# A change to a kernel

A Trainium2 kernel in raw Bass. Each change is traced through the code before it is run; then its result is given, and at the end why.

## The reference

~~~python
import numpy as np
import jax
import jax.numpy as jnp
def _softmax(x, axis=-1):
    return jax.nn.softmax(x, axis=axis)
def _gelu(x):
    return jax.nn.gelu(x, approximate=True)
def _silu(x):
    return jax.nn.silu(x)
def _sigmoid(x):
    return jax.nn.sigmoid(x)
def _layernorm(x, axis=-1, eps=1e-05):
    m = jnp.mean(x, axis=axis, keepdims=True)
    v = jnp.var(x, axis=axis, keepdims=True)
    return (x - m) / jnp.sqrt(v + eps)
def _scatter_add(tgt, idx, src, axis=0):
    return tgt.at[idx].add(src)
def _segment_sum(src, seg, n):
    return jax.ops.segment_sum(src, seg, n)
kernel_name = 'mk_adj_preln_d1_adj_r2_30725a'
def setup_inputs(seed: int=0):
    np.random.seed(seed)
    _w = jnp.asarray
    def _rec_inputs():
        import jax
        import jax.numpy as jnp
        _gk = jax.random.key(seed)
        x = -0.0005207 + 1.001 * jax.random.normal(jax.random.fold_in(_gk, 1), (8192, 128), jnp.float32)
        _a = jax.random.bernoulli(jax.random.fold_in(_gk, 2), 0.00195312, (8192, 8192))
        _a = jnp.logical_or(_a, jnp.swapaxes(_a, -1, -2))
        _a = jnp.logical_or(_a, jnp.eye(8192, dtype=bool))
        _af = _a.astype(jnp.float32)
        _af = _af * jax.random.uniform(jax.random.fold_in(_gk, 3), (8192, 8192), jnp.float32, 0.05, 1)
        adj = _af
        return (x, adj)
    x, adj = _rec_inputs()
    def _L0_gnn_setup():
        import jax, jax.numpy as jnp
        import numpy as np
        ALPHA = 0.1
        N, F = (8192, 128)
        key = jax.random.key(seed)
        k1, k2, k3 = jax.random.split(key, 3)
        x = jax.random.normal(k1, (N, F), dtype=jnp.float32)
        adj = jax.random.uniform(k2, (N, N), dtype=jnp.float32)
        h = jax.random.normal(k3, (N, F), dtype=jnp.float32)
        return {'x': x, 'adj': adj, 'h': h}
    _L0_gnn_all = _L0_gnn_setup()
    _L0_gnn_in = {k: v for k, v in _L0_gnn_all.items() if k in ('h',)}
    del _L0_gnn_all
    return {'x': x, 'adj': adj, 'L0_gnn_h': _L0_gnn_in['h']}
def reference(x, adj, L0_gnn_h):
    import jax
    import jax.numpy as jnp
    def _L0_gnn_ref(x, adj, h):
        import jax, jax.numpy as jnp
        import numpy as np
        ALPHA = 0.1
        N, F = (8192, 128)
        return (1.0 - ALPHA) * (adj @ x) + ALPHA * h
    h = jnp.maximum(_layernorm(x, axis=-1), 0.0)
    x = x + _L0_gnn_ref(h, adj, L0_gnn_h)
    return x
_drawn_inputs = setup_inputs
def setup_inputs(seed=0):
    import zlib
    import numpy as np
    out = dict(_drawn_inputs(seed))
    spreads = {}
    factors = {'L0_gnn_h': 3.787}
    for name, (base, spread) in spreads.items():
        noise = np.random.default_rng([zlib.crc32(name.encode()), seed]).standard_normal(out[name].shape)
        drawn = base * np.exp(spread * noise) if base else spread * noise
        out[name] = jnp.asarray(drawn.astype(out[name].dtype))
    for name, factor in factors.items():
        out[name] = (out[name] * factor).astype(out[name].dtype)
    return out
~~~

## The kernel

This version passes the check below.

~~~python
from contextlib import ExitStack
import concourse.bass as bass
from concourse import mybir
N, F = 8192, 128
P = 128
BLOCKS = N // P
SEG = 512
CHUNKS = N // SEG
QUAD = 4
PIECE = QUAD * SEG
ALPHA = 0.1
EPS = 1e-5
WIDE = 8
QUADS = WIDE // QUAD
WIDE_PIECES = BLOCKS * QUADS
TALL_PIECES = BLOCKS // QUAD
PIECES = WIDE_PIECES + (CHUNKS - WIDE) * TALL_PIECES
NATIVE = QUADS
RAW_SLOTS, SPLIT_SLOTS = 6, 3
EARLY, EARLY_LOW = 24, 6
PARTS = {_q: 2 for _q in range(EARLY)}
LOW_PARTS = {_q: 2 for _q in range(EARLY_LOW)}
PART = PIECE // 2
UNIT = 4
UNITS = BLOCKS // UNIT
X_RING, H_RING = 6, 4
GROUPS = [(0, 1), (1, UNIT)] + [(_b, _b + UNIT) for _b in range(UNIT, BLOCKS, UNIT)]
LOAD_X_AT = {4: 1}
STATS_AT, AGGREGATE_AT, SHIFT_AT = {3: list(range(UNIT, 2 * UNIT))}, {3: 2}, {4: 2}
SCALE_AT, HIGH_H_AT, LOW_H_AT = {5: (1, 0), 6: (1, 1)}, {6: 1}, {7: 1}
for _u in range(2, UNITS):
    _d = UNIT * QUADS * _u - 11
    LOAD_X_AT[_d] = _u
    for _k in range(UNIT):
        STATS_AT[_d + _k] = [_u * UNIT + _k]
    AGGREGATE_AT[_d + 4] = SHIFT_AT[_d + 5] = _u + 1
    SCALE_AT[_d + 7], SCALE_AT[_d + 8] = (_u, 0), (_u, 1)
    HIGH_H_AT[_d + 9] = LOW_H_AT[_d + 10] = _u
FINISH = [(0, WIDE_PIECES), (1, WIDE_PIECES + 3)]
for _j in range(1, CHUNKS - WIDE):
    FINISH.append((WIDE + _j - 1, WIDE_PIECES + TALL_PIECES * _j + 1))
    if _j + 1 < WIDE:
        FINISH.append((_j + 1, WIDE_PIECES + TALL_PIECES * _j + 8))
FINISH.append((CHUNKS - 1, PIECES))
FINISH_AT = {at: n for n, (_, at) in enumerate(FINISH)}
TURN_OF = {c: n for n, (c, _) in enumerate(FINISH)}
RES_RING = 8
RES_LOAD_AT, RES_SUM_AT = {}, {}
for _n, (_, _at) in enumerate(FINISH):
    RES_LOAD_AT[44 + 10 * _n if _n < RES_RING else _at - 9] = _n
    RES_SUM_AT[45 + 10 * _n if _n < RES_RING else _at - 8] = _n
WARM_UP = 15
def parts(q):
    n = PARTS.get(q, 1)
    width = PIECE // n
    return [(i, slice(i * width, (i + 1) * width)) for i in range(n)]
def split_through(q, i=None):
    own = PARTS.get(q, 1) if i is None else i + 1
    return sum(PARTS.get(k, 1) for k in range(NATIVE, q)) + own
def low_parts(q):
    n = LOW_PARTS.get(q, 1)
    width = PIECE // n
    return [(i, slice(i * width, (i + 1) * width)) for i in range(n)]
def low_through(q, i=None):
    own = LOW_PARTS.get(q, 1) if i is None else i + 1
    return sum(LOW_PARTS.get(k, 1) for k in range(NATIVE, q)) + own
def part_of(q, seg):
    return seg * PARTS.get(q, 1) // QUAD
def low_part_of(q, seg):
    return seg * LOW_PARTS.get(q, 1) // QUAD
def pieces_of_chunk(c):
    if c < WIDE:
        return WIDE_PIECES - QUADS + c // QUAD + 1
    return WIDE_PIECES + (c - WIDE + 1) * TALL_PIECES
def build(nc, x, adj_early, adj_wide, adj_tall, res, out):
    fp32, fp32r, bf16 = mybir.dt.float32, mybir.dt.float32r, mybir.dt.bfloat16
    ALU = mybir.AluOpType
    ACT = mybir.ActivationFunctionType
    ctx = ExitStack()
    with ctx:
        def sb(name, shape, dt=fp32):
            return ctx.enter_context(nc.sbuf_tensor(name, shape, dt))
        def sem(name):
            return ctx.enter_context(nc.semaphore(name))
        h_hi = sb("h_hi", [P, BLOCKS, F], fp32r)
        h_lo = sb("h_lo", [P, BLOCKS, F], fp32r)
        raw = sb("raw", [P, RAW_SLOTS, PIECE])
        a_hi = sb("a_hi", [P, SPLIT_SLOTS, PIECE], fp32r)
        a_lo = sb("a_lo", [P, SPLIT_SLOTS, PIECE], fp32r)
        x_sb = sb("x_sb", [P, X_RING * UNIT, F])
        h_full = sb("h_full", [P, H_RING * UNIT, F])
        res_sb = sb("res_sb", [P, 2, SEG])
        residual = sb("residual", [P, RES_RING, SEG])
        finished = sb("finished", [P, 2, SEG])
        stats = sb("stats", [P, BLOCKS, 6])
        mean_var = sb("mean_var", [P, BLOCKS, 2])
        var_eps = sb("var_eps", [P, BLOCKS])
        exponent = sb("exponent", [P, UNIT])
        rstd = sb("rstd", [P, BLOCKS])
        shift = sb("shift", [P, BLOCKS])
        warm = sb("warm", [P, SEG // 2], bf16)
        acc = ctx.enter_context(nc.psum_tensor("acc", [P, WIDE, SEG], fp32))
        x_landed = [sem(f"x_landed{n}") for n in range(UNITS + 1)]
        part_landed = [[sem(f"part_landed{s}_{i}") for i in range(2)] for s in range(RAW_SLOTS)]
        raw_landed = [sem(f"raw_landed{s}") for s in range(RAW_SLOTS)]
        res_landed = sem("res_landed")
        stored = [sem(f"stored{s}") for s in range(2)]
        warm_ready = sem("warm_ready")
        exponent_ready = sem("exponent_ready")
        stats_ready = sem("stats_ready")
        mean_var_ready = sem("mean_var_ready")
        var_eps_ready = sem("var_eps_ready")
        rstd_ready = sem("rstd_ready")
        positive_ready = sem("positive_ready")
        scale_ready = sem("scale_ready")
        first_h_ready = sem("first_h_ready")
        h_full_ready = sem("h_full_ready")
        h_hi_ready = sem("h_hi_ready")
        h_lo_ready = sem("h_lo_ready")
        hi_ready = sem("hi_ready")
        lo_ready = sem("lo_ready")
        piece_used = sem("piece_used")
        residual_ready = sem("residual_ready")
        finished_ready = sem("finished_ready")
        def landed_turn(q):
            return sum(1 for k in range(q % RAW_SLOTS, q + 1, RAW_SLOTS) if (k in PARTS) == (q in PARTS))
        def wait_landed(engine, q, i):
            if q in PARTS:
                engine.wait_ge(part_landed[q % RAW_SLOTS][i], 16 * landed_turn(q))
            else:
                engine.wait_ge(raw_landed[q % RAW_SLOTS], 16 * landed_turn(q))
        def in_x(k):
            return k % (X_RING * UNIT)
        def in_h(k):
            return k % (H_RING * UNIT)
        block = ctx.enter_context(nc.Block())
        @block.sync
        def _(sp):
            def load_x(n, a, b):
                if a >= X_RING * UNIT:
                    sp.wait_ge(h_full_ready, a // UNIT - X_RING + 1)
                sp.dma_start(x_sb[:, in_x(a):in_x(a) + b - a, :], x[:, a:b, :]).then_inc(x_landed[n], 16)
            def load_piece(q):
                if q >= RAW_SLOTS + NATIVE:
                    sp.wait_ge(lo_ready, low_through(q - RAW_SLOTS))
                elif q >= RAW_SLOTS:
                    sp.wait_ge(piece_used, q - RAW_SLOTS + 1)
                for i, cols in parts(q):
                    if q in PARTS:
                        source = adj_early[q, i, :, :]
                    elif q < WIDE_PIECES:
                        source = adj_wide[q - EARLY, :, :]
                    else:
                        source = adj_tall[q - WIDE_PIECES, :, :]
                    landed = part_landed[q % RAW_SLOTS][i] if q in PARTS else raw_landed[q % RAW_SLOTS]
                    sp.dma_start(raw[:, q % RAW_SLOTS, cols], source).then_inc(landed, 16)
            def load_residual(n):
                if n:
                    sp.wait_ge(residual_ready, n)
                sp.dma_start(res_sb[:, :, :], res[FINISH[n][0], :, :, :]).then_inc(res_landed, 16)
            def store(n):
                sp.wait_ge(finished_ready, n + 1)
                sp.dma_start(out[FINISH[n][0], :, :], finished[:, n % 2, :]).then_inc(stored[n % 2], 16)
            load_x(0, 0, 1)
            load_piece(0)
            load_x(1, 1, UNIT)
            for q in range(1, PIECES):
                if q in LOAD_X_AT:
                    u = LOAD_X_AT[q]
                    load_x(u + 1, u * UNIT, (u + 1) * UNIT)
                load_piece(q)
                if q in RES_LOAD_AT:
                    load_residual(RES_LOAD_AT[q])
                if q - RAW_SLOTS - 1 in FINISH_AT:
                    store(FINISH_AT[q - RAW_SLOTS - 1])
            last = len(FINISH) - 1
            sp.wait_ge(finished_ready, last + 1)
            sp.dma_start(out[FINISH[last][0], :, 0:SEG // 2],
                         finished[:, last % 2, 0:SEG // 2]).then_inc(stored[last % 2], 16)
            sp.wait_ge(finished_ready, last + 2)
            sp.dma_start(out[FINISH[last][0], :, SEG // 2:SEG],
                         finished[:, last % 2, SEG // 2:SEG]).then_inc(stored[last % 2], 16)
            sp.wait_ge(stored[(last + 1) % 2], 16 * ((last + 1) // 2))
            sp.wait_ge(stored[last % 2], 16 * (last // 2 + 2))
        @block.gpsimd
        def _(pool):
            nc.gpsimd.memset(warm[:, :], 0.0).then_inc(warm_ready, 1)
            nc.gpsimd.memset(exponent[:, :], -0.5).then_inc(exponent_ready, 1)
            pool.wait_ge(exponent_ready, 1)
            for g, (a, b) in enumerate(GROUPS):
                pool.wait_ge(var_eps_ready, g + 1)
                nc.gpsimd.tensor_tensor(rstd[:, a:b], var_eps[:, a:b], exponent[:, 0:b - a],
                                        ALU.pow).then_inc(rstd_ready, 1)
        @block.scalar
        def _(act):
            def scale_h(blocks):
                for k in blocks:
                    last = nc.scalar.activation(h_full[:, in_h(k), :], x_sb[:, in_x(k), :], ACT.Relu,
                                                bias=shift[:, k:k + 1], scale=rstd[:, k:k + 1])
                return last
            def high_h(u):
                act.wait_ge(h_full_ready, u + 1)
                a, at = u * UNIT, in_h(u * UNIT)
                nc.scalar.activation(h_hi[:, a:a + UNIT, :], h_full[:, at:at + UNIT, :],
                                     ACT.Copy).then_inc(h_hi_ready, 1)
            def scale_unit(u, half):
                a = u * UNIT + 2 * half
                if half == 0:
                    g = next(g for g, (first, end) in enumerate(GROUPS) if first <= a < end)
                    act.wait_ge(scale_ready, g)
                    if u >= H_RING:
                        act.wait_ge(h_lo_ready, u - H_RING + 1)
                last = scale_h(range(a, a + 2))
                if half == 1:
                    last.then_inc(h_full_ready, 1)
            act.wait_ge(scale_ready, 1)
            scale_h(range(1, UNIT)).then_inc(h_full_ready, 1)
            act.wait_ge(first_h_ready, 1)
            high_h(0)
            for q in range(NATIVE, PIECES):
                for i, cols in parts(q):
                    wait_landed(act, q, i)
                    if i == 0 and q >= NATIVE + SPLIT_SLOTS:
                        act.wait_ge(piece_used, q - SPLIT_SLOTS + 1)
                    nc.scalar.activation(a_hi[:, q % SPLIT_SLOTS, cols], raw[:, q % RAW_SLOTS, cols],
                                         ACT.Copy).then_inc(hi_ready, 1)
                if q in SCALE_AT:
                    scale_unit(*SCALE_AT[q])
                if q in HIGH_H_AT:
                    high_h(HIGH_H_AT[q])
        @block.vector
        def _(dve):
            def statistics(k):
                return nc.vector.bn_stats(stats[:, k, :], x_sb[:, in_x(k), :])
            def wait_x(k):
                if k % UNIT == 0 and k:
                    dve.wait_ge(x_landed[k // UNIT + 1], 16)
            def aggregate(g):
                a, b = GROUPS[g]
                dve.wait_ge(stats_ready, g + 1)
                for k in range(a, b):
                    last = nc.vector.bn_aggr(mean_var[:, k, :], stats[:, k, :])
                last.then_inc(mean_var_ready, 1)
                dve.wait_ge(mean_var_ready, g + 1)
                nc.vector.tensor_scalar(var_eps[:, a:b], mean_var[:, a:b, 1], EPS, None,
                                        ALU.add).then_inc(var_eps_ready, 1)
            def make_shift(g):
                a, b = GROUPS[g]
                dve.wait_ge(rstd_ready, g + 1)
                nc.vector.scalar_tensor_tensor(out=shift[:, a:b], in0=mean_var[:, a:b, 0], scalar=-1.0,
                                               in1=rstd[:, a:b], op0=ALU.mult,
                                               op1=ALU.mult).then_inc(scale_ready, 1)
            def low_h(u):
                a, at = u * UNIT, in_h(u * UNIT)
                dve.wait_ge(h_hi_ready, u + 1)
                nc.vector.tensor_tensor(h_lo[:, a:a + UNIT, :], h_full[:, at:at + UNIT, :],
                                        h_hi[:, a:a + UNIT, :].bitcast(fp32), ALU.subtract).then_inc(h_lo_ready, 1)
            def low_a(q):
                for i, cols in low_parts(q):
                    dve.wait_ge(hi_ready, split_through(q, i if q in LOW_PARTS else None))
                    if i == 0 and q >= NATIVE + SPLIT_SLOTS:
                        dve.wait_ge(piece_used, q - SPLIT_SLOTS + 1)
                    nc.vector.tensor_tensor(a_lo[:, q % SPLIT_SLOTS, cols], raw[:, q % RAW_SLOTS, cols],
                                            a_hi[:, q % SPLIT_SLOTS, cols].bitcast(fp32),
                                            ALU.subtract).then_inc(lo_ready, 1)
            def add_residual(n):
                dve.wait_ge(res_landed, 16 * (n + 1))
                if n >= RES_RING:
                    dve.wait_ge(finished_ready, n - RES_RING + 1)
                nc.vector.scalar_tensor_tensor(out=residual[:, n % RES_RING, :], in0=res_sb[:, 1, :], scalar=ALPHA,
                                               in1=res_sb[:, 0, :], op0=ALU.mult,
                                               op1=ALU.add).then_inc(residual_ready, 1)
            def finish(n, cols):
                c = FINISH[n][0]
                if cols.start == 0:
                    dve.wait_ge(residual_ready, n + 1)
                    dve.wait_ge(piece_used, pieces_of_chunk(c))
                    if n >= 2:
                        dve.wait_ge(stored[n % 2], 16 * (n // 2))
                nc.vector.scalar_tensor_tensor(out=finished[:, n % 2, cols], in0=acc[:, c % WIDE, cols],
                                               scalar=1.0 - ALPHA, in1=residual[:, n % RES_RING, cols],
                                               op0=ALU.mult, op1=ALU.add).then_inc(finished_ready, 1)
            dve.wait_ge(x_landed[0], 16)
            statistics(0).then_inc(stats_ready, 1)
            aggregate(0)
            nc.vector.tensor_scalar(x_sb[:, 0, :], x_sb[:, 0, :], mean_var[:, 0, 0:1], 0.0, ALU.subtract,
                                    ALU.max).then_inc(positive_ready, 1)
            dve.wait_ge(positive_ready, 1)
            dve.wait_ge(rstd_ready, 1)
            nc.vector.tensor_scalar(h_full[:, 0, :], x_sb[:, 0, :], rstd[:, 0:1], None,
                                    ALU.mult).then_inc(first_h_ready, 1)
            dve.wait_ge(x_landed[1], 16)
            for k in range(1, UNIT):
                last = statistics(k)
            last.then_inc(stats_ready, 1)
            aggregate(1)
            make_shift(1)
            low_h(0)
            for q in range(NATIVE, PIECES):
                low_a(q)
                for k in STATS_AT.get(q, []):
                    wait_x(k)
                    last = statistics(k)
                    if any(k == end - 1 for _, end in GROUPS):
                        last.then_inc(stats_ready, 1)
                if q in AGGREGATE_AT:
                    aggregate(AGGREGATE_AT[q])
                if q in SHIFT_AT:
                    make_shift(SHIFT_AT[q])
                if q in LOW_H_AT:
                    low_h(LOW_H_AT[q])
                if q in FINISH_AT:
                    finish(FINISH_AT[q], slice(0, SEG))
                if q in RES_SUM_AT:
                    add_residual(RES_SUM_AT[q])
            last = len(FINISH) - 1
            finish(last, slice(0, SEG // 2))
            finish(last, slice(SEG // 2, SEG))
        @block.tensor
        def _(pe):
            pe.wait_ge(warm_ready, 1)
            for _ in range(WARM_UP):
                nc.tensor.matmul(acc[:, WIDE - 1, 0:SEG // 2], warm[:, 0:P], warm[:, :], start=True, stop=True)
            pe.wait_ge(first_h_ready, 1)
            for q in range(NATIVE):
                for j in range(QUAD):
                    wait_landed(pe, q, part_of(q, j))
                    last = nc.tensor.matmul(acc[:, q * QUAD + j, :], h_full[:, 0, :],
                                            raw[:, q, j * SEG:(j + 1) * SEG], start=True, stop=False)
                last.then_inc(piece_used, 1)
            for q in range(NATIVE, WIDE_PIECES):
                k, quad, slot = q // QUADS, q % QUADS, q % SPLIT_SLOTS
                fresh = quad == 0 and (k == 1 or k % UNIT == 0)
                if fresh:
                    pe.wait_ge(h_hi_ready, k // UNIT + 1)
                for j in range(QUAD):
                    cols = slice(j * SEG, (j + 1) * SEG)
                    pe.wait_ge(hi_ready, split_through(q, part_of(q, j)))
                    nc.tensor.matmul(acc[:, quad * QUAD + j, :], h_hi[:, k, :], a_hi[:, slot, cols],
                                     start=False, stop=False)
                if fresh:
                    pe.wait_ge(h_lo_ready, k // UNIT + 1)
                for j in range(QUAD):
                    cols = slice(j * SEG, (j + 1) * SEG)
                    nc.tensor.matmul(acc[:, quad * QUAD + j, :], h_lo[:, k, :], a_hi[:, slot, cols],
                                     start=False, stop=False)
                for j in range(QUAD):
                    cols = slice(j * SEG, (j + 1) * SEG)
                    pe.wait_ge(lo_ready, low_through(q, low_part_of(q, j)))
                    last = nc.tensor.matmul(acc[:, quad * QUAD + j, :], h_hi[:, k, :], a_lo[:, slot, cols],
                                            start=False, stop=(k == BLOCKS - 1))
                last.then_inc(piece_used, 1)
            for q in range(WIDE_PIECES, PIECES):
                c, p = WIDE + (q - WIDE_PIECES) // TALL_PIECES, (q - WIDE_PIECES) % TALL_PIECES
                slot, bank = q % SPLIT_SLOTS, acc[:, c % WIDE, :]
                if p == 0:
                    pe.wait_ge(finished_ready, TURN_OF[c % WIDE] + 1)
                pe.wait_ge(hi_ready, split_through(q))
                for b in range(QUAD):
                    k, cols = p * QUAD + b, slice(b * SEG, (b + 1) * SEG)
                    nc.tensor.matmul(bank, h_hi[:, k, :], a_hi[:, slot, cols], start=(k == 0), stop=False)
                    nc.tensor.matmul(bank, h_lo[:, k, :], a_hi[:, slot, cols], start=False, stop=False)
                pe.wait_ge(lo_ready, low_through(q))
                for b in range(QUAD):
                    k, cols = p * QUAD + b, slice(b * SEG, (b + 1) * SEG)
                    last = nc.tensor.matmul(bank, h_hi[:, k, :], a_lo[:, slot, cols], start=False,
                                            stop=(k == BLOCKS - 1))
                last.then_inc(piece_used, 1)
def kernel(x, adj, L0_gnn_h):
    import numpy as np
    import concourse.bacc as bacc
    from concourse.bass_utils import run_bass_kernel_spmd
    x, adj, h0 = np.asarray(x), np.asarray(adj), np.asarray(L0_gnn_h)
    wide = WIDE * SEG
    adj_wide = np.ascontiguousarray(
        adj[:wide].reshape(QUADS, QUAD, SEG, BLOCKS, P).transpose(3, 0, 4, 1, 2)
    ).reshape(WIDE_PIECES, P, PIECE)
    adj_early = np.ascontiguousarray(adj_wide[:EARLY].reshape(EARLY, P, 2, PART).transpose(0, 2, 1, 3))
    adj_tall = np.ascontiguousarray(
        adj[wide:].reshape(CHUNKS - WIDE, SEG, TALL_PIECES, QUAD, P).transpose(0, 2, 4, 3, 1)
    ).reshape(PIECES - WIDE_PIECES, P, PIECE)
    x_t = x.reshape(CHUNKS, SEG, F).transpose(0, 2, 1)
    h0_t = h0.reshape(CHUNKS, SEG, F).transpose(0, 2, 1)
    arrays = {
        "x_dram": np.ascontiguousarray(x.reshape(BLOCKS, P, F).transpose(1, 0, 2)),
        "early_dram": adj_early,
        "wide_dram": np.ascontiguousarray(adj_wide[EARLY:]),
        "tall_dram": adj_tall,
        "res_dram": np.ascontiguousarray(np.stack([x_t, h0_t], axis=2)),
    }
    nc = bacc.Bacc("TRN2", target_bir_lowering=False, num_devices=1)
    ins = [nc.dram_tensor(name, a.shape, mybir.dt.from_np(a.dtype), kind="ExternalInput").ap()
           for name, a in arrays.items()]
    out = nc.dram_tensor("out_dram", (CHUNKS, F, SEG), mybir.dt.float32, kind="ExternalOutput").ap()
    build(nc, *ins, out)
    result = run_bass_kernel_spmd(nc, [arrays], core_ids=[0]).results[0]["out_dram"]
    return np.ascontiguousarray(result.reshape(CHUNKS, F, SEG).transpose(0, 2, 1)).reshape(N, F)
~~~

## The check

Each version is built for the chip and then run in the instruction-level simulator with its race detector on. The run must end, and the outputs must be finite and agree with the reference within bounds. A version can fail by a data race, a semaphore race, a deadlock, NaN or inf, wrong values, a read of memory that it has not written, or a refusal by the build. The simulator fills memory that was never written with NaN and refuses most reads of bytes that still belong to an earlier tile.

## Change 1, to the kernel above

~~~diff
--- before.py
+++ after.py
@@ -122,6 +122,7 @@
         piece_used = sem("piece_used")
         residual_ready = sem("residual_ready")
         finished_ready = sem("finished_ready")
+        first_half_summed = sem("first_half_summed")
         def landed_turn(q):
             return sum(1 for k in range(q % RAW_SLOTS, q + 1, RAW_SLOTS) if (k in PARTS) == (q in PARTS))
         def wait_landed(engine, q, i):
@@ -274,7 +275,11 @@
                 c = FINISH[n][0]
                 if cols.start == 0:
                     dve.wait_ge(residual_ready, n + 1)
+                if cols.stop < SEG:
+                    dve.wait_ge(first_half_summed, 1)
+                else:
                     dve.wait_ge(piece_used, pieces_of_chunk(c))
+                if cols.start == 0:
                     if n >= 2:
                         dve.wait_ge(stored[n % 2], 16 * (n // 2))
                 nc.vector.scalar_tensor_tensor(out=finished[:, n % 2, cols], in0=acc[:, c % WIDE, cols],
@@ -361,11 +366,20 @@
                     nc.tensor.matmul(bank, h_hi[:, k, :], a_hi[:, slot, cols], start=(k == 0), stop=False)
                     nc.tensor.matmul(bank, h_lo[:, k, :], a_hi[:, slot, cols], start=False, stop=False)
                 pe.wait_ge(lo_ready, low_through(q))
+                if q < PIECES - 1:
+                    for b in range(QUAD):
+                        k, cols = p * QUAD + b, slice(b * SEG, (b + 1) * SEG)
+                        last = nc.tensor.matmul(bank, h_hi[:, k, :], a_lo[:, slot, cols], start=False,
+                                                stop=(k == BLOCKS - 1))
+                    last.then_inc(piece_used, 1)
+            q, slot, bank = PIECES - 1, (PIECES - 1) % SPLIT_SLOTS, acc[:, (CHUNKS - 1) % WIDE, :]
+            for half, done in ((slice(0, SEG // 2), first_half_summed), (slice(SEG // 2, SEG), piece_used)):
                 for b in range(QUAD):
-                    k, cols = p * QUAD + b, slice(b * SEG, (b + 1) * SEG)
-                    last = nc.tensor.matmul(bank, h_hi[:, k, :], a_lo[:, slot, cols], start=False,
-                                            stop=(k == BLOCKS - 1))
-                last.then_inc(piece_used, 1)
+                    k = BLOCKS - QUAD + b
+                    cols = slice(b * SEG + half.start, b * SEG + half.stop)
+                    last = nc.tensor.matmul(bank[:, half], h_hi[:, k, :], a_lo[:, slot, cols], start=False,
+                                            stop=(k == BLOCKS - 1 and half.stop == SEG))
+                last.then_inc(done, 1)
 def kernel(x, adj, L0_gnn_h):
     import numpy as np
     import concourse.bacc as bacc
~~~

### Trace

1. The diff, in order.
 - Hunk 1: new semaphore `first_half_summed`.
 - Hunk 2, `finish`: the accumulator wait now depends on `cols.stop`. A call ending below `SEG` waits on `first_half_summed`, and any other waits on `piece_used`. The `stored` wait keeps its condition `cols.start == 0`.
 - Hunk 3, tensor engine: the low-part matmuls of tall pieces run inside the loop only for `q < PIECES - 1`. The last piece's low matmuls follow the loop in two column halves of bank 7. The first half increments `first_half_summed` and the second `piece_used`.

2. Semaphore budget. The semaphores number 17 in `x_landed`, 12 in `part_landed`, 6 in `raw_landed`, 1 in `res_landed`, 2 in `stored` and 17 other single ones, making 55. The new one makes 56, against the 256 that the Trainium skill's overview gives per core. This closes.

3. Constants for the last piece. `WIDE_PIECES` is 64*2 = 128, `TALL_PIECES` is 16, and `PIECES` is 128 + 8*16 = 256. For q = 255, c = 8 + 127//16 = 15, p = 15, slot = 255 % 3 = 0, and the bank is 15 % 8 = 7. The added line computes `(CHUNKS - 1) % WIDE` = 7 and slot 0, the same values. `k = BLOCKS - QUAD + b` gives 60 to 63, equal to p*4 + b.

4. Are the columns right? For b = 0 the first half reads `a_lo` columns 0:256 and the second 256:512. For b = 3 they are 1536:1792 and 1792:2048. The outputs are `bank[:, 0:256]` and `bank[:, 256:512]`. Each of the 512 outputs gets four low products, as before. Moving width 256 and output width 256 match. The operands stay fp32r, with SBUF inputs and a PSUM output, so the new matmuls are of the same legal form.

5. Does the last piece lose a wait? `pe.wait_ge(lo_ready, low_through(q))` stands before the new `if q < PIECES - 1`, so it still runs for q = 255. `hi_ready` was waited on before the high products. The writers of `a_hi`, `a_lo`, `h_hi` and `h_lo` are therefore ordered before both halves.

6. Accumulation flags. All halves use `start=False`, and the only `start=True` in chunk 15 is k = 0 of piece 240. Nothing clears the bits of bank 7 between the halves, so each half adds onto its partial sum. `stop=True` is set only for the second half's k = 63. The first half is thus read before a stop. The Trainium skill's PSUM page says `last_mm` has no observable effect on hardware and that a synchronised read of a partial sum is allowed. The arithmetic closes.

7. Counts on `piece_used`. Two native pieces, 126 wide pieces and tall pieces 128 to 254 give 255 increments, and the second half gives the 256th. `pieces_of_chunk(15)` is 128 + 8*16 = 256. Other finishes call with `slice(0, SEG)`: `cols.stop` is 512, so the `else` branch keeps their old wait. For n = 0, c = 0, it is 128 - 2 + 0 + 1 = 127, as before. `act` and `dve` wait at most for q - 3 + 1 = 253 at q = 255. No count moves.

8. Deadlock? `finish(last, slice(0, 256))` waits on `residual_ready` for 16, then `first_half_summed` 1, then `stored[1]` 16*(15//2) = 112, which are the stores of turns 1, 3, ..., 13. None waits on the final finish: the vector queue has issued `low_a(255)` earlier and the tensor engine needs only that. The store at `FINISH_AT[q - 7]` for turn 14 has at = 128 + 16*7 + 1 = 241, reached at q = 248. The sync engine's last waits are `finished_ready` 16 and 17, met by the two halves. No cycle exists.

9. Does the single `first_half_summed` increment meet a different wait? It has one increment, on the b = 3 matmul of the first half, and one wait at 1. The skill's TensorE page has matmuls completing in program order, so all four first-half matmuls and the earlier high products are complete. The semaphore use closes.

10. What may overlap now? After `last.then_inc(first_half_summed, 1)` the tensor queue goes straight to `nc.tensor.matmul(bank[:, 256:512], ...)` for b = 0 to 3. There is no wait between the halves. On the vector queue the satisfied wait releases `in0=acc[:, 7, 0:256]`. The bytes are disjoint: the read covers bytes 0 to 1023 of the bank in each partition, and the writes cover bytes 1024 to 2047.

11. Are disjoint bytes enough? Each bank is 2 KiB per partition, which is exactly 512 fp32 values, so both halves are one bank. Both accesses span 128 partitions and therefore all four quadrants. The skill's PSUM page states that a TensorE write and a VectorE access on the same bank and quadrant at the same time raise `PSUM_COLLISION`, disjoint columns included, and that the hardware does not arbitrate.

12. Does some other line serialise them? The vector read needs `first_half_summed`, `residual_ready` and `stored[1]`. The first is the newest event; the residual of turn 15 is summed at q = 256 - 8 = 248, and the store of turn 13 was issued well before. So the read becomes ready almost when the second-half matmuls start. Four fp32r matmuls of 256 columns outlast a semaphore hop. Nothing makes the tensor engine await `finished_ready` 16, and nothing makes the first vector read await `piece_used` 256. In the old code the first half waited on `piece_used` 256, so no bank 7 matmul remained.

13. Remaining places. The second finish waits on `piece_used` 256 and reads after all writes. `finished[:, 1, 0:256]` and `finished[:, 1, 256:512]` are disjoint, and the reuse guard on `stored[1]` ran in the first call. Earlier banks are still guarded by `finished_ready, TURN_OF[c % WIDE] + 1` at p = 0.

14. Weighing. Values, counts, legality and progress all trace clean. A fault remains: the vector read of bank 7 columns 0:256 is unordered with tensor writes to columns 256:512 of the same bank, and the issue order makes them overlap on practically every schedule. The check counts a PSUM bank conflict among data races. Some doubt remains only over whether the detector compares banks or bytes. The forecast is a data race reported on bank 7.

Verdict before the run: it fails with a data race (chance of passing: 12 in 100).

### Result

The version failed with a data race.

~~~text
PsumBankConflict: PSUM bank conflict (core 0): DVE READ(acc) and the earlier PE WRITE(acc) both use PSUM bank 7, partitions 0-31, and nothing orders them: the earlier instruction is PE instruction #3075 and engine DVE is only synchronized with PE instructions through #3071.
Prior Instruction I-7171 :  PE Matmult out=[dt.float32@acc_set+3840:[[4096, 128], [1, 256]]] in=[dt.float32r@a_lo_set+1792:[[6144, 128], [1, 256]], dt.float32r@h_hi_set+8064:[[8192, 128], [1, 128]]] start_tensor_calc=False stop_tensor_calc=True tile_size=(128, 128) tile_position=(0, 0)  update:S[piece_used]++1
Current Instruction I-2778 : DVE TensorScalarPtr wait:S[stored1]>=112 out=[dt.float32@finished_set+512:[[1024, 128], [1, 256]]] in=[dt.float32@acc_set+3584:[[4096, 128], [1, 256]], 0.9, dt.float32@residual_set+3584:[[4096, 128], [1, 256]]] op0=AluOpType.mult reverse0=False op1=AluOpType.add reverse1=False apply_transpose=False is_tensor_scalar_addr=False is_scalar_tensor_tensor=True is_tensor_tensor_scan=False negate_second_output=False  update:S[finished_ready]++1
~~~

## Trying a fix

Steps 10 to 12 found this: DVE I-2778 reads `acc`+3584, while PE #3075 (I-7171) writes +3840, both bank 7, and DVE is synchronized only through #3071. The halves need separate banks from k = 0; bank 0 is free by then, and a wait would end the overlap.

~~~diff
--- before.py
+++ after.py
@@ -283,5 +283,6 @@
                     if n >= 2:
                         dve.wait_ge(stored[n % 2], 16 * (n // 2))
-                nc.vector.scalar_tensor_tensor(out=finished[:, n % 2, cols], in0=acc[:, c % WIDE, cols],
+                bank = 0 if cols.start else c % WIDE
+                nc.vector.scalar_tensor_tensor(out=finished[:, n % 2, cols], in0=acc[:, bank, cols],
                                                scalar=1.0 - ALPHA, in1=residual[:, n % RES_RING, cols],
                                                op0=ALU.mult, op1=ALU.add).then_inc(finished_ready, 1)
@@ -358,26 +359,35 @@
             for q in range(WIDE_PIECES, PIECES):
                 c, p = WIDE + (q - WIDE_PIECES) // TALL_PIECES, (q - WIDE_PIECES) % TALL_PIECES
-                slot, bank = q % SPLIT_SLOTS, acc[:, c % WIDE, :]
+                slot, sums = q % SPLIT_SLOTS, [(c % WIDE, 0, SEG)]
+                if c == CHUNKS - 1:
+                    sums = [(c % WIDE, 0, SEG // 2), (0, SEG // 2, SEG)]
                 if p == 0:
                     pe.wait_ge(finished_ready, TURN_OF[c % WIDE] + 1)
                 pe.wait_ge(hi_ready, split_through(q))
                 for b in range(QUAD):
-                    k, cols = p * QUAD + b, slice(b * SEG, (b + 1) * SEG)
-                    nc.tensor.matmul(bank, h_hi[:, k, :], a_hi[:, slot, cols], start=(k == 0), stop=False)
-                    nc.tensor.matmul(bank, h_lo[:, k, :], a_hi[:, slot, cols], start=False, stop=False)
+                    k = p * QUAD + b
+                    for bank, first, end in sums:
+                        cols = slice(b * SEG + first, b * SEG + end)
+                        nc.tensor.matmul(acc[:, bank, first:end], h_hi[:, k, :], a_hi[:, slot, cols],
+                                         start=(k == 0), stop=False)
+                        nc.tensor.matmul(acc[:, bank, first:end], h_lo[:, k, :], a_hi[:, slot, cols],
+                                         start=False, stop=False)
                 pe.wait_ge(lo_ready, low_through(q))
                 if q < PIECES - 1:
                     for b in range(QUAD):
-                        k, cols = p * QUAD + b, slice(b * SEG, (b + 1) * SEG)
-                        last = nc.tensor.matmul(bank, h_hi[:, k, :], a_lo[:, slot, cols], start=False,
-                                                stop=(k == BLOCKS - 1))
+                        k = p * QUAD + b
+                        for bank, first, end in sums:
+                            cols = slice(b * SEG + first, b * SEG + end)
+                            last = nc.tensor.matmul(acc[:, bank, first:end], h_hi[:, k, :], a_lo[:, slot, cols],
+                                                    start=False, stop=(k == BLOCKS - 1))
                     last.then_inc(piece_used, 1)
-            q, slot, bank = PIECES - 1, (PIECES - 1) % SPLIT_SLOTS, acc[:, (CHUNKS - 1) % WIDE, :]
-            for half, done in ((slice(0, SEG // 2), first_half_summed), (slice(SEG // 2, SEG), piece_used)):
+            slot = (PIECES - 1) % SPLIT_SLOTS
+            for bank, half, done in (((CHUNKS - 1) % WIDE, slice(0, SEG // 2), first_half_summed),
+                                     (0, slice(SEG // 2, SEG), piece_used)):
                 for b in range(QUAD):
                     k = BLOCKS - QUAD + b
                     cols = slice(b * SEG + half.start, b * SEG + half.stop)
-                    last = nc.tensor.matmul(bank[:, half], h_hi[:, k, :], a_lo[:, slot, cols], start=False,
-                                            stop=(k == BLOCKS - 1 and half.stop == SEG))
+                    last = nc.tensor.matmul(acc[:, bank, half], h_hi[:, k, :], a_lo[:, slot, cols], start=False,
+                                            stop=(k == BLOCKS - 1))
                 last.then_inc(done, 1)
 def kernel(x, adj, L0_gnn_h):
~~~

The first finish reads bank 7 while the remaining matmuls write bank 0. Reusing bank 0 at piece 240 is guarded: `TURN_OF[7] + 1` is 14, and chunk 8 finished at turn 2. Each bank gets its own `start` and `stop`, and `piece_used` still ends at 256. The new risk is a slip in the split columns or an unseen rule on the halved matmuls, though that width was already built and run. A pass is strongly expected. Chance of passing: 93 in 100.

The patched version passed the check.

The pass confirms that no reported conflict remains; the patched version was not run on a chip. The patch cures the fault and keeps the early first finish. The price is that 188 matmuls of 512 columns in chunk 15 become 376 of 256, with bank 0 taken as well.

## Why change 1 failed

The rule that decides is that a bank within a quadrant is shared whatever the columns, as the PSUM page of the Trainium skill states. Before the change, the `piece_used` wait for 256 protected both halves, since the only last increment came after all low matmuls.

On a chip. The harm comes when the accesses overlap in time: the same page gives error status 1004 and mostly wrong data for colliding readers. That overlap on a chip is not run.

The trace in hindsight. The forecast was right. Steps 10 to 12 decided it.

Step 8 is false in "The sync engine's last waits are `finished_ready` 16 and 17". Those are followed by waits on `stored[0]` at 16*8 = 128 and `stored[1]` at 16*(7 + 2) = 144. Both counts are reached, so the absence of a cycle stands.

Step 12's "outlast a semaphore hop" and step 14's "practically every schedule" are estimates of timing. The report needs only the missing order.

The doubt in step 14, banks or bytes, is settled: the checker compares the bank and its partitions, here 0-31.

To carry over. When a PSUM result is split by columns so that one half is drained while the other is still accumulated, check that every matmul into that bank and quadrant is ordered before the read or after it, not only those into the columns that are read; otherwise give the halves separate banks.
